# A change to a kernel

A Trainium2 kernel in Tile. Each change is traced through the code before it is run; then its result is given, and at the end why.

## The kernel

This version passes the check below. Lines that stand in the diff are not repeated here, as marked.

~~~python
import math
from contextlib import ExitStack
import concourse.bass as bass
import concourse.tile as tile
from concourse import mybir
from concourse._compat import with_exitstack
from concourse.masks import make_identity
F32 = mybir.dt.float32
F32R = mybir.dt.float32r
BF16 = mybir.dt.bfloat16
AF = mybir.ActivationFunctionType
ALU = mybir.AluOpType
AX = mybir.AxisListType
P = 128
NHEADS = 16
DK = 8
NG = 4
# ... lines 18 to 25 stand in the diff
DEN_MIN = 1e-9
JITTER2 = 0.02
@with_exitstack
def post_ln_layer(
    ctx: ExitStack,
    tc: tile.TileContext,
    x: bass.AP,
    wqT: bass.AP,
    bq: bass.AP,
    wkT: bass.AP,
    bk: bass.AP,
    wvT: bass.AP,
    bv: bass.AP,
    woT: bass.AP,
    bo: bass.AP,
    gateT: bass.AP,
    w1T: bass.AP,
    w2T: bass.AP,
    w3T: bass.AP,
    out: bass.AP,
):
    nc = tc.nc
    B, L, D = x.shape
    E, F = w1T.shape[1], w1T.shape[2]
    NT = L // P
    NFC = F // P
    SCALE = 1.0 / math.sqrt(DK)
    assert D == P and L == 512 and NT == 4
    const = ctx.enter_context(tc.tile_pool(name="const", bufs=1))
    work = ctx.enter_context(tc.tile_pool(name="work", bufs=2))
    small = ctx.enter_context(tc.tile_pool(name="small", bufs=2))
# ... lines 57 to 70 stand in the diff
    def load_x(b):
        xt = work.tile([P, NT, D], F32, tag="xt", name=f"xt{b}", bufs=3)
        nc.sync.dma_start(xt, x[b].rearrange("(p t) d -> p t d", t=NT))
        xts[b] = xt
    load_x(0)
    dense = const.tile([P, 4, D], F32, name="dense")
    for i, w in enumerate((wqT, wkT, wvT, woT)):
        nc.sync.dma_start(dense[:, i, :], w)
    gate = const.tile([P, E], F32, name="gate")
    nc.sync.dma_start(gate, gateT)
    bvb = const.tile([P, D], F32, name="bvb")
    nc.sync.dma_start(bvb, bv.partition_broadcast(P))
    bob = const.tile([P, D], F32, name="bob")
    nc.sync.dma_start(bob, bo.partition_broadcast(P))
    bqk = const.tile([P, 2], F32, name="bqk")
    for i, bias in enumerate((bq, bk)):
        nc.sync.dma_start(bqk[:, i : i + 1], bias.rearrange("(d o) -> d o", o=1))
    NOPS = 3
    qts, kts, mts = [], [], []
    for i in range(NOPS):
        qts.append(const.tile([P, 2, L], F32R, name=f"qt{i}"))
        kts.append(const.tile([P, 2, L], F32R, name=f"kt{i}"))
        mts.append(const.tile([P, 2, L], BF16, name=f"mt{i}"))
    ones_b = const.tile([P, P], BF16, name="ones_b")
    nc.gpsimd.memset(ones_b, 1.0)
    ident_b = const.tile([P, P], BF16, name="ident_b")
    nc.vector.tensor_copy(ident_b, ident)
    keymask = const.tile([P, 1], F32, name="keymask")
    nc.vector.memset(keymask, 1.0)
    nc.vector.memset(keymask[0:1, :], 0.0)
    vaugs = []
    for i in range(2):
        va = const.tile([P, NT, NHEADS, HV], F32, name=f"vaug{i}")
        nc.gpsimd.memset(va, 0.0)
        nc.gpsimd.memset(va[:, :, :, 16:18], 2.0)
        nc.vector.tensor_scalar(
            va[:, 0, :, 17:18], va[:, 0, :, 17:18], keymask, None, ALU.mult
        )
        vaugs.append(va)
    revidx = const.tile([P, E], F32, name="revidx")
    for e in range(E):
        nc.vector.memset(revidx[:, e : e + 1], float(E - e))
    mhalf = const.tile([P, NT], F32, name="mhalf")
    nc.vector.memset(mhalf, -0.5)
    WROW = 2 * F + NFC * D
    wcat = dram.tile([E * P, WROW], F32, name="wcat")
    def concat_weights():
        rows = wcat.rearrange("(e p) c -> p e c", p=P)
# ... lines 119 to 128 stand in the diff
        before, before, pattern=[[1, P]], compare_op=ALU.is_gt, fill=0.0, base=0,
        channel_multiplier=-1,
    )
    zeros = const.tile([P, 512], F32, name="zeros")
    nc.gpsimd.memset(zeros, 0.0)
    ones = const.tile([P, P], F32, name="ones")
    nc.gpsimd.memset(ones, 1.0)
    ones8 = const.tile([P, E], F32, name="ones8")
    nc.vector.memset(ones8, 1.0)
    zero8 = const.tile([P, E], F32, name="zero8")
# ... lines 139 to 145 stand in the diff
    pidx_i = const.tile([P, 1], mybir.dt.int32, name="pidx_i")
    nc.gpsimd.iota(pidx_i, pattern=[[0, 1]], base=0, channel_multiplier=1)
    pidx = const.tile([P, 1], F32, name="pidx")
# ... lines 149 to 155 stand in the diff
        for t in range(NT):
            nc.vector.bn_stats(st[:, t, :], z[:, t, :])
            if t % 2 == 1:
                yield None
        for t in range(NT):
            nc.vector.bn_aggr(mv[:, t, :], st[:, t, :])
        rs = small.tile([P, NT], F32, tag="lnrs", name=f"lnrs{tag}")
        nc.vector.tensor_scalar_add(rs, mv[:, :, 1], LN_EPS)
        nc.gpsimd.tensor_tensor(rs, rs, mhalf, ALU.pow)
        yield None
        yield None
        off = small.tile([P, NT], F32, tag="lnoff", name=f"lnoff{tag}")
        nc.vector.scalar_tensor_tensor(off, mv[:, :, 0], -1.0, rs, ALU.mult, ALU.mult)
        for t in range(NT):
            nc.scalar.activation(
                dst[:, t, :], z[:, t, :], AF.Identity, bias=off[:, t : t + 1],
# ... lines 172 to 182 stand in the diff
        xTs[b] = xT
        qkrows[b] = [
            dram.tile([NHEADS, HR, L], F32, tag=f"{n}row", name=f"{n}row{b}") for n in "qk"
# ... lines 186 to 193 stand in the diff
            nc.vector.scalar_tensor_tensor(
                lo, qk, bqk[:, i : i + 1], hi.bitcast(F32), ALU.add, ALU.subtract
            )
            for r, src in enumerate(((hi, lo, lo, hi), (hi, lo, hi, lo))[i]):
                nc.sync.dma_start(rows[:, DK * r : DK * r + DK, :], src.bitcast(F32))
    def values(b):
        yield ONE
        xt, xT = xts.pop(b), xTs.pop(b)
        xb = work.tile([P, NT, D], F32, tag="xb", name=f"xb{b}", bufs=3)
        nc.gpsimd.tensor_tensor(
# ... lines 204 to 215 stand in the diff
            bvb.rearrange("p (h d) -> p h d", d=DK).unsqueeze(1).to_broadcast([P, NT, NHEADS, DK]),
            ALU.add,
        )
        nc.gpsimd.tensor_copy(va[:, 1:NT, :, DK : 2 * DK], va[:, 1:NT, :, 0:DK])
        nc.vector.tensor_scalar(
            va[:, 0, :, DK : 2 * DK], va[:, 0, :, 0:DK], keymask, None, ALU.mult
        )
        xbs[b], vas[b] = xb, va
    def operands(b, half):
        return tuple(o[(2 * b + half) % NOPS] for o in (qts, kts, mts))
    def load_operands(b, half):
        for o, rows in zip(operands(b, half), qkrows[b]):
            nc.sync.dma_start(
                o.bitcast(F32),
                rows[8 * half : 8 * half + 8, :, :].rearrange("(s j) r l -> (j r) s l", j=4),
            )
    def maxima(b, n):
        half, s, t, m = n // 16, n // 8 % 2, n // 2 % 4, 1 - n % 2
# ... lines 234 to 248 stand in the diff
        pc = small.tile([P, NT, 4, NPC, 2], BF16, tag="pc", name=f"pc{b}_{half}")
        for r in range(NPC):
            nc.vector.tensor_copy(pc[:, :, :, r, :], nm)
            if r < NPC - 1:
                rest = small.tile([P, NT, 4, 2], F32, tag="rest", name=f"rest{b}_{half}_{r}")
                nc.vector.tensor_tensor(rest, nm, pc[:, :, :, r, :], ALU.subtract)
# ... lines 255 to 263 stand in the diff
        mT = work.tile([n, L], BF16, tag="mT", name=f"mT{b}_{half}", bufs=1)
        nc.scalar.copy(mT, pm[0:n, 0:L])
        mt = operands(b, half)[2]
        for j in range(4):
# ... lines 268 to 278 stand in the diff
                if first:
                    nc.tensor.matmul(
                        pc[:, u, :], ones_b[at : at + NPC, :], mt[at : at + NPC, g % 2, :],
                        start=True, stop=False,
                    )
                else:
                    nc.tensor.matmul(
                        pc[:, u, :], kt[at : at + HR, g % 2, c * P : (c + 1) * P],
                        qt[at : at + HR, g % 2, :], start=False, stop=True,
# ... lines 288 to 308 stand in the diff
            oTs[b, g] = oT
    def after_attention(b, grp):
        at = work.tile([P, NT, D], F32, tag="at", name=f"at{b}", bufs=1)
# ... lines 312 to 318 stand in the diff
        n = NT * NHEADS
        heads = aw.rearrange("p t h r -> p (t h) r")
        nc.vector.scalar_tensor_tensor(
            heads[:, :, 17], heads[:, :, 16], DEN_MIN, heads[:, :, 17], ALU.mult, ALU.max
        )
        den = small.tile([P, n, 2], F32, tag="den", name=f"den{b}")
        nc.vector.reciprocal(den, heads[:, :, 16:18])
        yield None
        both = work.tile([P, n, 2, DK], F32, tag="both", name=f"both{b}", bufs=1)
        nc.vector.tensor_tensor(
            both,
            heads[:, :, 0:16].rearrange("p h (s d) -> p h s d", d=DK),
            den.unsqueeze(3).to_broadcast([P, n, 2, DK]),
            ALU.mult,
        )
        nc.gpsimd.tensor_tensor(
            at.rearrange("p t (h d) -> p (t h) d", d=DK), both[:, :, 0, :], both[:, :, 1, :], ALU.add
# ... lines 336 to 352 stand in the diff
        )
# ... lines 354 to 376 stand in the diff
            self.oh = group.tile([P, SPG, 2 * NT, E], F32, tag="oh", name=f"oh{g}")
            self.count = zero8
    xgs = []
    for i in range(2):
        xgs.append(dram.tile([E * CAP, D], F32, name=f"xg{i}", bufs=1))
    CLEARS = 8
    def clear(i, part):
        rows = E * CAP // CLEARS
        wide = rows * D // P
        nc.sync.dma_start(
            xgs[i][part * rows : (part + 1) * rows, :]
            .rearrange("(p r) d -> p (r d)", p=P).rearrange("p (n c) -> p n c", c=512),
# ... lines 389 to 402 stand in the diff
        oh = grp.oh[:, i, :, :].rearrange("p (s t) e -> p s t e", s=2)
        ix = small.tile([P, 2, NT], F32, tag="ix", name=f"ix{b}")
        wide = [P, NT, E]
        for s in range(2):
            yield None
            if s == 1:
                nc.vector.scalar_tensor_tensor(
                    lg[:, 1, :, :], oh[:, 0, :, :], -BIG, lg[:, 0, :, :], ALU.mult, ALU.add
                )
            nc.vector.tensor_reduce(mx[:, s, :], lg[:, s, :, :], AX.X, ALU.max)
            eq = small.tile(wide, F32, tag="eq", name=f"eq{b}_{s}")
            nc.vector.tensor_tensor(
                eq, lg[:, s, :, :], mx[:, s, :].unsqueeze(2).to_broadcast(wide), ALU.is_equal
            )
            nc.vector.tensor_tensor(eq, eq, revidx.unsqueeze(1).to_broadcast(wide), ALU.mult)
            nc.vector.tensor_reduce(ix[:, s, :], eq, AX.X, ALU.max)
            nc.vector.tensor_tensor(
                oh[:, s, :, :], eq, ix[:, s, :].unsqueeze(2).to_broadcast(wide), ALU.is_equal
            )
        yield None
        ab = small.tile(wide, F32, tag="ab", name=f"ab{b}")
        nc.vector.scalar_tensor_tensor(
            ab, lg[:, 0, :, :], -1.0, lg[:, 0, :, :], ALU.mult, ALU.max
        )
        fac = small.tile([P, 2, NT, E], F32, tag="fac", name=f"fac{b}")
        for s in range(2):
            nc.vector.tensor_tensor(
                fac[:, s, :, :], ab, mx[:, s, :].unsqueeze(2).to_broadcast(wide), ALU.max
            )
        yield None
        dif = small.tile([P, 2 * NT, E], F32, tag="dif", name=f"dif{b}")
        nc.vector.tensor_tensor(
            dif,
            mx.rearrange("p s t -> p (s t)").unsqueeze(2).to_broadcast([P, 2 * NT, E]),
            lg.rearrange("p s t e -> p (s t) e"),
            ALU.subtract,
        )
        keep = small.tile([P, 2 * NT, E], F32, tag="keep", name=f"keep{b}")
        nc.vector.scalar_tensor_tensor(
            keep, fac.rearrange("p s t e -> p (s t) e"), JITTER2, dif, ALU.mult, ALU.is_ge
        )
        ez = small.tile([P, 2 * NT, E], F32, tag="ez", name=f"ez{b}")
        nc.scalar.activation(ez, dif, AF.Exp, scale=-1.0)
        yield None
        nc.vector.tensor_tensor(ez, ez, keep, ALU.mult)
        sm = small.tile([P, 2 * NT], F32, tag="sm", name=f"sm{b}")
        nc.vector.tensor_reduce(sm, ez, AX.X, ALU.add)
        nc.vector.reciprocal(sm, sm)
        nc.vector.scalar_tensor_tensor(
            ez, oh.rearrange("p s t e -> p (s t) e"), 0.5,
            sm.unsqueeze(2).to_broadcast([P, 2 * NT, E]), ALU.mult, ALU.mult,
        )
        nc.vector.tensor_reduce(
            grp.wts[:, i, :, :], ez.rearrange("p (s t) e -> p s t e", s=2), AX.X, ALU.add
        )
        sel = small.tile(wide, F32, tag="sel", name=f"sel{b}")
        nc.vector.tensor_tensor(sel, oh[:, 0, :, :], oh[:, 1, :, :], ALU.add)
# ... lines 460 to 468 stand in the diff
        rank = small.tile([P, NT + 1, E], F32, tag="rank", name=f"rank{b}")
        nc.vector.tensor_copy(rank[:, 0, :], grp.count)
        for t in range(NT):
            nc.vector.tensor_tensor(
                rank[:, t + 1, :], rank[:, t, :], pre[:, 1, t, :], ALU.add
            )
        grp.count = rank[:, NT, :]
        full = small.tile(wide, F32, tag="full", name=f"full{b}")
        nc.vector.tensor_tensor(
            full, rank[:, 0:NT, :], pre[:, 0, :, :], ALU.add
        )
        yield None
        own = small.tile([P, 2, NT, E], F32, tag="own", name=f"own{b}")
        for s in range(2):
# ... lines 483 to 489 stand in the diff
            for s in range(2):
# ... lines 491 to 506 stand in the diff
        end = small.tile([P, E], F32, tag="pl_end", name=f"pl_end{g}")
        nc.vector.tensor_tensor_scan(end, ones8, num, 0.0, ALU.mult, ALU.add)
# ... lines 509 to 636 stand in the diff
            for s in range(2):
# ... lines 638 to 644 stand in the diff
        xr = work.tile([P, NT, D], F32, tag="xr", name=f"xr{b}", bufs=1)
        nc.sync.dma_start(xr.rearrange("p t d -> p (t d)"), grp.x1[i])
        z = work.tile([P, NT, D], F32, tag="z", name=f"z2_{b}")
        for t in range(NT):
            w = grp.wts[:, i, :, t : t + 1]
            nc.vector.scalar_tensor_tensor(
                z[:, t, :], yt[:, 0, t, :], w[:, 0, :], xr[:, t, :], ALU.mult, ALU.add
            )
            nc.vector.scalar_tensor_tensor(
                z[:, t, :], yt[:, 1, t, :], w[:, 1, :], z[:, t, :], ALU.mult, ALU.add
            )
            if t % 2 == 1:
                yield None
        y = work.tile([P, NT, D], F32, tag="y", name=f"y{b}", bufs=1)
        yield from layernorm(y, z, f"f{b}")
        nc.sync.dma_start(out[b].rearrange("(p t) d -> p t d", t=NT), y)
# ... lines 661 to 667 stand in the diff
            self.gen = gen
# ... lines 669 to 674 stand in the diff
    def call(f, *args):
        yield None
        f(*args)
    for b in range(B):
        at = UNITS * b
        if b > 0:
            start(at - UNITS + 5, call(load_operands, b, 0))
            start(at - UNITS + 20, call(load_operands, b, 1))
            start(at - UNITS + 3, values(b))
        if b > 1:
            start(at - 2 * UNITS + 8, call(load_x, b))
            start(at - 2 * UNITS + 22, project(b))
    start(-LEAD + 1, call(load_x, 1))
    start(-LEAD + 4, project(1))
    start(-LEAD + 8, values(0))
    for part in range(CLEARS):
        start(-8 + 5 * part, call(clear, 0, part))
        start(2 * UNITS + 8 * part, call(clear, 1, part))
# ... lines 693 to 711 stand in the diff
            if ahead:
                pm = maxima(*divmod(turn + LEAD, UNITS))
            if now:
                exponentials(b, n, next(unit))
            if ahead:
                reduce_maxima(*pm)
                if (turn + LEAD) % 16 == 15:
                    gen = put_maxima((turn + LEAD) // UNITS, (turn + LEAD) % UNITS // 16)
                    active.insert(0, Steps(gen))
            while late:
# ... lines 722 to 732 stand in the diff
                    last_final = turn
# ... lines 734 to 746 stand in the diff
                        continue
# ... lines 748 to 761 stand in the diff
    ):
        everything()
def kernel(**inputs):
    import numpy as np
    import concourse.bacc as bacc
    from concourse.bass_utils import run_bass_kernel_spmd
    def lay(a, *perm):
        a = np.asarray(a)
        return np.ascontiguousarray(a.transpose(perm) if perm else a)
    g = {k: np.asarray(v) for k, v in inputs.items()}
    E, F, D = g["L0_ffn_w1"].shape
    laid = {
        "x": lay(g["L0_attn_x"]),
        "wqT": lay(g["L0_attn_Wq"], 1, 0), "bq": lay(g["L0_attn_bq"]),
        "wkT": lay(g["L0_attn_Wk"], 1, 0), "bk": lay(g["L0_attn_bk"]),
        "wvT": lay(g["L0_attn_Wv"], 1, 0), "bv": lay(g["L0_attn_bv"]),
        "woT": lay(g["L0_attn_Wo"], 1, 0), "bo": lay(g["L0_attn_bo"]),
        "gateT": lay(g["L0_ffn_gate_w"], 1, 0),
        "w1T": lay(g["L0_ffn_w1"], 2, 0, 1),
        "w2T": lay(g["L0_ffn_w2"].reshape(E, D, F // P, P), 3, 0, 2, 1),
        "w3T": lay(g["L0_ffn_w3"], 2, 0, 1),
    }
    nc = bacc.Bacc("TRN2", target_bir_lowering=False, num_devices=1)
    arrays, args = {}, []
    for name, a in laid.items():
        arrays[f"in_{name}"] = a
        args.append(
            nc.dram_tensor(f"in_{name}", a.shape, mybir.dt.from_np(a.dtype), kind="ExternalInput").ap()
        )
    args.append(nc.dram_tensor("out_0", laid["x"].shape, F32, kind="ExternalOutput").ap())
    with tile.TileContext(nc) as tc:
        post_ln_layer(tc, *args)
    r = run_bass_kernel_spmd(nc, [arrays], core_ids=[0])
    return r.results[0]["out_0"]
~~~

## The check

Each version is built for the chip and then run in the instruction-level simulator with its race detector on. The run must end, and the outputs must be finite and agree with the reference within bounds. A version can fail by a data race, a semaphore race, a deadlock, NaN or inf, wrong values, a read of memory that it has not written, or a refusal by the build. The simulator fills memory that was never written with NaN and refuses most reads of bytes that still belong to an earlier tile. Tile gives a tile its slot at its first write; tiles of one tag take their slots in the order in which the code first writes them, while other ready work may be reordered; a deadlock over slots is found when the kernel is built.

## Change 1, to the kernel above

~~~diff
--- before.py
+++ after.py
@@ -18,8 +18,8 @@
 HR = 32
 NPC = 3
 HV = 32
-SPG = 4
-NTOK = 256
+GROUPS = (3, 4, 4, 3, 2)
+SPG = max(GROUPS)
 BIG = 3.0e38
 LEAD = 20
 LN_EPS = 1e-5
@@ -57,14 +57,41 @@
     ps = ctx.enter_context(tc.tile_pool(name="ps", bufs=1, space=bass.MemoryType.PSUM))
     group = ctx.enter_context(tc.tile_pool(name="group", bufs=3))
     dram = ctx.enter_context(tc.tile_pool(name="dram", bufs=2, space=bass.MemoryType.DRAM))
-    homes = {"psc": ["psc"], "pmx": ["pmx", "psc"], "ph": ["ph"], "av": ["av"], "one": ["one"]}
-    def psum(kind, name, dtype=F32):
-        home = homes[kind]
-        home.append(home.pop(0))
-        shape = [P, 512] if kind in ("av", "one") else [P, 2, 512]
-        if dtype == BF16:
-            shape[-1] *= 2
-        return ps.tile(shape, dtype, tag=home[-1], name=name)
+    banks = ps.tile([P, 8, 512], F32, name="banks")
+    AV = 7
+    freed = {k: 0 for k in range(AV)}
+    held = []
+    dealt = [0]
+    def age(*ks):
+        return min(dealt[0] - freed[k] if k in freed else -1 for k in ks)
+    def take(k):
+        del freed[k]
+        return k
+    def release(*ks):
+        for k in ks:
+            assert k not in freed
+            freed[k] = dealt[0]
+    def pair_free():
+        return any(age(k, k + 1) >= 0 for k in (0, 2, 4))
+    def take_pair():
+        k = max((0, 2, 4), key=lambda k: age(k, k + 1))
+        assert age(k, k + 1) >= 0
+        return take(k), take(k + 1)
+    def pair(ks):
+        return banks[:, ks[0] : ks[1] + 1, :]
+    def one(dtype=F32):
+        def worth(k):
+            return age(k, k ^ 1) - 800 if k < 6 else min(age(k), 800)
+        k = max(sorted(freed), key=worth)
+        held.append(take(k))
+        bank = banks[:, k, :]
+        return bank if dtype == F32 else bank.bitcast(dtype)
+    def mm(out, lhsT, rhs, start=True, stop=True):
+        nc.tensor.matmul(out, lhsT, rhs, start=start, stop=stop)
+        dealt[0] += 2 * rhs.shape[-1]
+    def turned(out, src, identity):
+        nc.tensor.transpose(out, src, identity)
+        dealt[0] += P
     ident = const.tile([P, P], F32, name="ident")
     make_identity(nc, ident)
     xts = {}
@@ -119,10 +146,11 @@
         nc.sync.dma_start(rows[:, :, 0:F], w1T)
         nc.sync.dma_start(rows[:, :, F : 2 * F], w3T)
         nc.sync.dma_start(rows[:, :, 2 * F : WROW], w2T.rearrange("p e c d -> p e (c d)"))
+    def tiles_of(cap):
+        return 2 * cap // P + E - 1
     CAP = SPG * L
-    JT = CAP // NTOK
-    KT = 2 * CAP // NTOK + E - 1
-    SUB = NTOK // P
+    JT = CAP // P
+    KT = tiles_of(CAP)
     before = const.tile([P, P], F32, name="before")
     nc.gpsimd.memset(before, 1.0)
     nc.gpsimd.affine_select(
@@ -139,7 +167,7 @@
     nc.vector.memset(zero8, 0.0)
     edge = const.tile([P, JT], F32, name="edge")
     for j in range(JT):
-        nc.vector.memset(edge[:, j : j + 1], float(j * NTOK))
+        nc.vector.memset(edge[:, j : j + 1], float(j * P))
     kidx = const.tile([P, KT], F32, name="kidx")
     for k in range(KT):
         nc.vector.memset(kidx[:, k : k + 1], float(k))
@@ -149,7 +177,7 @@
     nc.vector.tensor_copy(pidx, pidx_i)
     def transposed(dst, src_tiles):
         for t, s in enumerate(src_tiles):
-            nc.tensor.transpose(dst[:, t * P : (t + 1) * P], s, ident)
+            turned(dst[:, t * P : (t + 1) * P], s, ident)
     def layernorm(dst, z, tag):
         st = small.tile([P, NT, 6], F32, tag="lnst", name=f"lnst{tag}")
         mv = small.tile([P, NT, 2], F32, tag="lnmv", name=f"lnmv{tag}")
@@ -172,11 +200,14 @@
                 scale=rs[:, t : t + 1],
             )
     ONE = "one"
+    PAIR = "pair"
+    TURN = "turn"
+    SCORE = 680
     qkrows, xTs, vas, xbs, nms, oTs = {}, {}, {}, {}, {}, {}
     def project(b):
         xt = xts[b]
         yield ONE
-        pt = psum("one", f"pxT{b}")
+        pt = one()
         transposed(pt, [xt[:, t, :] for t in range(NT)])
         xT = work.tile([P, L], F32, tag="xT", name=f"xT{b}", bufs=3)
         nc.scalar.copy(xT, pt)
@@ -186,8 +217,8 @@
         ]
         for i, rows in enumerate(qkrows[b]):
             yield ONE
-            qk = psum("one", f"pqk{b}_{i}")
-            nc.tensor.matmul(qk, dense[:, i, :], xT, start=True, stop=True)
+            qk = one()
+            mm(qk, dense[:, i, :], xT)
             hi = work.tile([P, L], F32R, tag=f"hi{i}", name=f"hi{i}_{b}", bufs=1)
             nc.scalar.activation(hi, qk, AF.Identity, bias=bqk[:, i : i + 1])
             lo = work.tile([P, L], F32R, tag=f"lo{i}", name=f"lo{i}_{b}", bufs=1)
@@ -204,12 +235,9 @@
             xb, xt, bob.unsqueeze(1).to_broadcast([P, NT, D]), ALU.add
         )
         va = vaugs[b % 2]
-        pv = psum("one", f"pv{b}")
-        for t in range(NT):
-            nc.tensor.matmul(
-                pv[:, t * D : (t + 1) * D], xT[:, t * P : (t + 1) * P], dense[:, 2, :],
-                start=True, stop=True,
-            )
+        pv = one()
+        for t in range(NT):
+            mm(pv[:, t * D : (t + 1) * D], xT[:, t * P : (t + 1) * P], dense[:, 2, :])
         nc.vector.tensor_tensor(
             va[:, :, :, 0:DK],
             pv.rearrange("p (t h d) -> p t h d", t=NT, d=DK),
@@ -234,15 +262,18 @@
         qt, kt, _ = operands(b, half)
         if n % 16 == 0:
             nms[b, half] = small.tile([P, NT, 2, 4], F32, tag="nm", name=f"nm{b}_{half}")
-        pm = psum("pmx", f"pmx{b}_{n}")
+        ks = take_pair()
+        pm = pair(ks)
         for u in range(2):
             at = slice(HR * (2 * m + u), HR * (2 * m + u + 1))
             nc.tensor.matmul(
                 pm[:, u, :], qt[at, s, t * P : (t + 1) * P], kt[at, s, :], start=True, stop=True
             )
-        return pm, nms[b, half][:, t, s, 2 * m : 2 * m + 2]
-    def reduce_maxima(pm, nm):
-        nc.vector.tensor_reduce(nm, pm, AX.X, ALU.max, negate=True)
+        dealt[0] += SCORE // 2
+        return ks, nms[b, half][:, t, s, 2 * m : 2 * m + 2]
+    def reduce_maxima(ks, nm):
+        nc.vector.tensor_reduce(nm, pair(ks), AX.X, ALU.max, negate=True)
+        release(*ks)
     def put_maxima(b, half):
         yield None
         nm = nms.pop((b, half)).rearrange("p t s j -> p t j s")
@@ -255,9 +286,9 @@
                 nm = rest
         yield ONE
         n = 8 * NPC
-        pm = psum("one", f"pnm{b}_{half}", BF16)
-        for t in range(NT):
-            nc.tensor.transpose(
+        pm = one(BF16)
+        for t in range(NT):
+            turned(
                 pm[0:n, t * P : (t + 1) * P],
                 pc[:, t, :, :, :].rearrange("p j r s -> p (j r s)"), ident_b,
             )
@@ -268,11 +299,12 @@
             nc.sync.dma_start(
                 mt[HR * j : HR * j + NPC, :, :], mT[2 * NPC * j : 2 * NPC * (j + 1), :]
             )
-    exs, avs = {}, {}
+    exs = {}
     def scores(b, n):
         g, c, m = n // 8, n // 2 % 4, n % 2
         qt, kt, mt = operands(b, g // 2)
-        pc = psum("psc", f"psc{b}_{n}")
+        ks = take_pair()
+        pc = pair(ks)
         for first in (True, False):
             for u in range(2):
                 at = HR * (2 * m + u)
@@ -288,21 +320,22 @@
                     )
             if first:
                 yield
-        yield pc
-    def exponentials(b, n, pc):
+        dealt[0] += SCORE // 2
+        yield ks
+    def exponentials(b, n, ks):
         ex = work.tile([P, 2, L], F32, tag="ex", name=f"ex{b}_{n}", bufs=4)
-        nc.scalar.activation(ex, pc, AF.Exp, scale=SCALE)
+        nc.scalar.activation(ex, pair(ks), AF.Exp, scale=SCALE)
+        release(*ks)
         exs[b, n] = ex
     def weighted(b, n):
         g, c = n // 8, n // 2 % 4
-        if c == 0:
-            avs[b] = psum("av", f"av{b}_{g}")
-        av, ex = avs[b], (exs.pop((b, n)), exs.pop((b, n + 1)))
+        av, ex = banks[:, AV, :], (exs.pop((b, n)), exs.pop((b, n + 1)))
         for j in range(4):
             nc.tensor.matmul(
                 av[32 * j : 32 * j + 32, :], vas[b][:, c, 4 * g + j, :], ex[j // 2][:, j % 2, :],
                 start=(c == 0), stop=(c == NT - 1),
             )
+        dealt[0] += 2 * L
         if c == NT - 1:
             oT = work.tile([P, L], F32, tag="oT", name=f"oT{b}_{g}", bufs=5)
             nc.scalar.copy(oT, av)
@@ -312,7 +345,7 @@
         aw = work.tile([P, NT, NHEADS, HV], F32, tag="aw", name=f"aw{b}", bufs=1)
         for t in range(NT):
             yield ONE
-            po = psum("one", f"po{b}_{t}")
+            po = one()
             transposed(po, [oTs[b, g][:, t * P : (t + 1) * P] for g in range(NG)])
             nc.scalar.copy(aw[:, t, :, :], po.rearrange("p (h r) -> p h r", r=HV))
         yield None
@@ -336,17 +369,14 @@
         )
         yield None
         yield ONE
-        pa = psum("one", f"pat{b}")
+        pa = one()
         transposed(pa, [at[:, t, :] for t in range(NT)])
         aT = work.tile([P, L], F32, tag="aT", name=f"aT{b}", bufs=1)
         nc.scalar.copy(aT, pa)
         yield ONE
-        pa = psum("one", f"pa{b}")
-        for t in range(NT):
-            nc.tensor.matmul(
-                pa[:, t * D : (t + 1) * D], aT[:, t * P : (t + 1) * P], dense[:, 3, :],
-                start=True, stop=True,
-            )
+        pa = one()
+        for t in range(NT):
+            mm(pa[:, t * D : (t + 1) * D], aT[:, t * P : (t + 1) * P], dense[:, 3, :])
         z = work.tile([P, NT, D], F32, tag="z", name=f"z{b}")
         nc.vector.tensor_tensor(
             z, pa.rearrange("p (t d) -> p t d", d=D), xbs.pop(b), ALU.add
@@ -354,23 +384,25 @@
         yield None
         x1 = work.tile([P, NT, D], F32, tag="x1", name=f"x1_{b}")
         yield from layernorm(x1, z, f"a{b}")
-        nc.sync.dma_start(grp.x1[b % SPG], x1.rearrange("p t d -> p (t d)"))
+        nc.sync.dma_start(grp.x1[b - grp.first], x1.rearrange("p t d -> p (t d)"))
         yield ONE
-        px = psum("one", f"px1{b}")
+        px = one()
         transposed(px, [x1[:, t, :] for t in range(NT)])
         x1T = work.tile([P, L], F32, tag="x1T", name=f"x1T{b}", bufs=1)
         nc.scalar.copy(x1T, px)
         yield from route(b, x1, x1T, grp)
-        if b % SPG == SPG - 1:
+        if b == grp.first + grp.size - 1:
             yield None
             plan(grp)
             ready.append(grp)
     class Group:
         def __init__(self, g):
-            self.g = g
+            self.g, self.size, self.first = g, GROUPS[g], sum(GROUPS[:g])
+            self.cap = self.size * L
+            self.tiles = tiles_of(self.cap)
             self.puts = f"puts{g}"
-            self.xg = xgs[g % 2]
-            self.yg = dram.tile([KT * NTOK, D], F32, tag="yg", name=f"yg{g}")
+            self.xg = xgs[g % 2][0 : E * self.cap, :]
+            self.yg = dram.tile([KT * P, D], F32, tag="yg", name=f"yg{g}")
             self.x1 = dram.tile([SPG, P, NT * D], F32, tag="x1d", name=f"x1d{g}", bufs=3)
             self.wts = group.tile([P, SPG, 2, NT], F32, tag="wts", name=f"wts{g}")
             self.rank = group.tile([P, SPG, 2, NT], F32, tag="rk", name=f"rk{g}")
@@ -389,14 +421,11 @@
             zeros.unsqueeze(1).to_broadcast([P, wide // 512, 512]),
         )
     def route(b, x1, x1T, grp):
-        i = b % SPG
+        i = b - grp.first
         yield ONE
-        pg = psum("one", f"pg{b}")
-        for t in range(NT):
-            nc.tensor.matmul(
-                pg[:, t * E : (t + 1) * E], x1T[:, t * P : (t + 1) * P], gate,
-                start=True, stop=True,
-            )
+        pg = one()
+        for t in range(NT):
+            mm(pg[:, t * E : (t + 1) * E], x1T[:, t * P : (t + 1) * P], gate)
         lg = small.tile([P, 2, NT, E], F32, tag="lg", name=f"lg{b}")
         nc.scalar.copy(lg[:, 0, :, :], pg[:, 0 : NT * E].rearrange("p (t e) -> p t e", e=E))
         mx = small.tile([P, 2, NT], F32, tag="mx", name=f"mx{b}")
@@ -460,9 +489,9 @@
         yield ONE
         flat = sel.rearrange("p t e -> p (t e)")
         n = NT * E
-        pk = psum("one", f"prk{b}")
-        nc.tensor.matmul(pk[:, 0:n], before, flat, start=True, stop=True)
-        nc.tensor.matmul(pk[:, n : 2 * n], ones, flat, start=True, stop=True)
+        pk = one()
+        mm(pk[:, 0:n], before, flat)
+        mm(pk[:, n : 2 * n], ones, flat)
         pre = small.tile([P, 2, NT, E], F32, tag="pre", name=f"pre{b}")
         nc.scalar.copy(pre, pk[:, 0 : 2 * n].rearrange("p (s t e) -> p s t e", s=2, e=E))
         yield None
@@ -483,7 +512,9 @@
             nc.vector.tensor_tensor(own[:, s, :, :], oh[:, s, :, :], full, ALU.mult)
         nc.vector.tensor_reduce(grp.rank[:, i, :, :], own, AX.X, ALU.add)
         slot = small.tile([P, 2, NT], F32, tag="slot", name=f"slot{b}")
-        nc.vector.tensor_scalar(slot, ix, -float(CAP), float(E * CAP), ALU.mult, ALU.add)
+        nc.vector.tensor_scalar(
+            slot, ix, -float(grp.cap), float(E * grp.cap), ALU.mult, ALU.add
+        )
         sloti = small.tile([P, 2, NT], mybir.dt.int32, tag="sloti", name=f"sloti{b}")
         nc.vector.tensor_tensor(sloti, slot, grp.rank[:, i, :, :], ALU.add)
         for t in range(NT):
@@ -491,16 +522,17 @@
                 put = nc.gpsimd.indirect_dma_start(
                     out=grp.xg, out_offset=bass.IndirectOffsetOnAxis(ap=sloti[:, s, t : t + 1], axis=0),
                     in_=x1[:, t, :], in_offset=None,
-                    bounds_check=E * CAP - 1, oob_is_err=True,
+                    bounds_check=E * grp.cap - 1, oob_is_err=True,
                 )
                 tc.declare_no_dep(put.ins, group=grp.puts, reason="rows of different tokens")
                 tc.add_to_no_dep_group(grp.puts, put.ins)
     def plan(grp):
         g, I32 = grp.g, mybir.dt.int32
+        JT, KT = grp.cap // P, grp.tiles
         full = small.tile([P, E, JT], F32, tag="pl_full", name=f"pl_full{g}")
         nc.vector.tensor_tensor(
             full, grp.count.unsqueeze(2).to_broadcast([P, E, JT]),
-            edge.unsqueeze(1).to_broadcast([P, E, JT]), ALU.is_gt,
+            edge[:, 0:JT].unsqueeze(1).to_broadcast([P, E, JT]), ALU.is_gt,
         )
         num = small.tile([P, E], F32, tag="pl_num", name=f"pl_num{g}")
         nc.vector.tensor_reduce(num, full, AX.X, ALU.add)
@@ -509,128 +541,114 @@
         past = small.tile([P, KT, E], F32, tag="pl_past", name=f"pl_past{g}")
         wide = [P, KT, E]
         nc.vector.tensor_tensor(
-            past, kidx.unsqueeze(2).to_broadcast(wide), end.unsqueeze(1).to_broadcast(wide), ALU.is_ge
+            past, kidx[:, 0:KT].unsqueeze(2).to_broadcast(wide), end.unsqueeze(1).to_broadcast(wide), ALU.is_ge
         )
         ek = small.tile([P, KT], F32, tag="pl_ek", name=f"pl_ek{g}")
         nc.vector.tensor_reduce(ek, past, AX.X, ALU.add)
         nc.vector.tensor_tensor(past, past, num.unsqueeze(1).to_broadcast(wide), ALU.mult)
         jk = small.tile([P, KT], F32, tag="pl_jk", name=f"pl_jk{g}")
         nc.vector.tensor_reduce(jk, past, AX.X, ALU.add)
-        nc.vector.tensor_tensor(jk, kidx, jk, ALU.subtract)
+        nc.vector.tensor_tensor(jk, kidx[:, 0:KT], jk, ALU.subtract)
         nc.vector.tensor_scalar_min(ek, ek, float(E - 1))
         nc.vector.tensor_scalar_min(jk, jk, float(JT - 1))
         grp.wrow = group.tile([P, KT], I32, tag="wrow", name=f"wrow{g}")
         nc.vector.tensor_scalar(grp.wrow, ek, float(P), pidx, ALU.mult, ALU.add)
         nc.vector.tensor_scalar(jk, jk, float(P), pidx, ALU.mult, ALU.add)
         grp.xrow = group.tile([P, KT], I32, tag="xrow", name=f"xrow{g}")
-        nc.vector.scalar_tensor_tensor(grp.xrow, ek, float(CAP // SUB), jk, ALU.mult, ALU.add)
+        nc.vector.scalar_tensor_tensor(grp.xrow, ek, float(grp.cap), jk, ALU.mult, ALU.add)
         first = small.tile([P, E], F32, tag="pl_first", name=f"pl_first{g}")
         nc.vector.tensor_tensor(first, end, num, ALU.subtract)
-        nc.vector.tensor_scalar_mul(first, first, float(NTOK))
-        n = SPG * 2 * NT
+        nc.vector.tensor_scalar_mul(first, first, float(P))
+        n = grp.size * 2 * NT
         base = small.tile([P, n, E], F32, tag="pl_base", name=f"pl_base{g}")
         nc.vector.tensor_tensor(
-            base, grp.oh.rearrange("p i q e -> p (i q) e"),
+            base, grp.oh[:, 0 : grp.size, :, :].rearrange("p i q e -> p (i q) e"),
             first.unsqueeze(1).to_broadcast([P, n, E]), ALU.mult,
         )
         back = small.tile([P, n], F32, tag="pl_back", name=f"pl_back{g}")
         nc.vector.tensor_reduce(back, base, AX.X, ALU.add)
         grp.yrow = group.tile([P, SPG, 2, NT], I32, tag="yrow", name=f"yrow{g}")
         nc.vector.tensor_tensor(
-            grp.yrow.rearrange("p i s t -> p (i s t)"), back,
-            grp.rank.rearrange("p i s t -> p (i s t)"), ALU.add,
+            grp.yrow[:, 0 : grp.size, :, :].rearrange("p i s t -> p (i s t)"), back,
+            grp.rank[:, 0 : grp.size, :, :].rearrange("p i s t -> p (i s t)"), ALU.add,
         )
     def fetch(grp, k):
         g = grp.g
-        ws = work.tile([P, WROW], F32, tag="ws", name=f"ws{g}_{k}", bufs=4)
+        ws = work.tile([P, WROW], F32, tag="ws", name=f"ws{g}_{k}", bufs=6)
         nc.gpsimd.indirect_dma_start(
             out=ws, out_offset=None, in_=wcat,
             in_offset=bass.IndirectOffsetOnAxis(ap=grp.wrow[:, k : k + 1], axis=0),
             bounds_check=E * P - 1, oob_is_err=True,
         )
-        xs = work.tile([P, NTOK], F32, tag="xs", name=f"xs{g}_{k}", bufs=4)
+        xs = work.tile([P, D], F32, tag="xs", name=f"xs{g}_{k}", bufs=4)
         nc.gpsimd.indirect_dma_start(
-            out=xs, out_offset=None, in_=grp.xg.rearrange("(r i) d -> r (i d)", i=SUB),
+            out=xs, out_offset=None, in_=grp.xg,
             in_offset=bass.IndirectOffsetOnAxis(ap=grp.xrow[:, k : k + 1], axis=0),
-            bounds_check=E * CAP // SUB - 1, oob_is_err=True,
+            bounds_check=E * grp.cap - 1, oob_is_err=True,
         )
         return ws, xs
     def experts(grp):
-        g = grp.g
-        got, xsTs, hTs, fTs = {}, {}, {}, {}
-        def up(k, fp):
-            ws = got[k][0]
-            ph = psum("ph", f"ph{g}_{k}_{fp}")
-            for s in range(2):
-                for i in range(2):
-                    f = s * F + (2 * fp + i) * P
-                    nc.tensor.matmul(
-                        ph[:, s, i * NTOK : (i + 1) * NTOK], ws[:, f : f + P], xsTs[k],
-                        start=True, stop=True,
+        g, KT = grp.g, grp.tiles
+        got, xsTs, hTs = {}, {}, {}
+        def up(k, s, ks):
+            for c in range(NFC):
+                if c == NFC // 2:
+                    yield None
+                f = s * F + c * P
+                mm(banks[:, ks[s], c * P : (c + 1) * P], got[k][0][:, f : f + P], xsTs[k])
+        def activate(k, ks):
+            th = work.tile([P, 512], F32, tag="th", name=f"th{g}_{k}", bufs=2)
+            nc.scalar.activation(th, banks[:, ks[0], :], AF.Tanh, scale=0.5)
+            hTs[k] = work.tile([P, 512], F32, tag="hT", name=f"hT{g}_{k}", bufs=4)
+            def rest():
+                nc.vector.scalar_tensor_tensor(th, th, 1.0, banks[:, ks[0], :], ALU.add, ALU.mult)
+                nc.vector.tensor_tensor(hTs[k], th, banks[:, ks[1], :], ALU.mult)
+                release(*ks)
+            return rest
+        def down_and_turn(j, k):
+            pt = one()
+            yx = work.tile([P, 2, D], F32, tag="yx", name=f"yx{g}_{k}", bufs=3)
+            lo, hi = 0 if j >= 0 else 1, 2 if k < KT else 1
+            if k < KT:
+                turned(pt[:, D : 2 * D], got[k][1], ident)
+                xsTs[k] = yx[:, 1, :]
+            if j >= 0:
+                ws, hT = got.pop(j)[0], hTs.pop(j)
+                for c in range(NFC):
+                    mm(
+                        pt[:, 0:D], hT[:, c * P : (c + 1) * P],
+                        ws[:, 2 * F + c * D : 2 * F + (c + 1) * D],
+                        start=(c == 0), stop=(c == NFC - 1),
                     )
-            th = work.tile([P, 512], F32, tag="th", name=f"th{g}_{k}_{fp}", bufs=2)
-            nc.scalar.activation(th, ph[:, 0, :], AF.Tanh, scale=0.5)
-            hT = work.tile([P, 512], F32, tag="hT", name=f"hT{g}_{k}_{fp}", bufs=4)
-            hTs[k, fp] = hT
-            def rest():
-                nc.vector.scalar_tensor_tensor(th, th, 1.0, ph[:, 0, :], ALU.add, ALU.mult)
-                nc.vector.tensor_tensor(hT, th, ph[:, 1, :], ALU.mult)
-            late.append(rest)
-        def down_and_turn(j, k):
-            pt = psum("one", f"pd{g}_{j}_{k}")
-            if k < KT:
-                xs = got[k][1]
-                transposed(pt[:, NTOK:], [xs[:, i * D : (i + 1) * D] for i in range(SUB)])
+            nc.scalar.copy(
+                yx[:, lo:hi, :], pt[:, lo * D : hi * D].rearrange("p (s d) -> p s d", d=D)
+            )
             if j >= 0:
-                ws = got.pop(j)[0]
-                for f in range(NFC):
-                    nc.tensor.matmul(
-                        pt[:, 0:NTOK], ws[:, 2 * F + f * D : 2 * F + (f + 1) * D],
-                        hTs[j, f // 2][:, f % 2 * NTOK : (f % 2 + 1) * NTOK],
-                        start=(f == 0), stop=(f == NFC - 1),
-                    )
-                fTs[j] = work.tile([P, NTOK], F32, tag="fT", name=f"fT{g}_{j}")
-                nc.scalar.copy(fTs[j], pt[:, 0:NTOK])
-            if k < KT:
-                xsTs[k] = work.tile([P, NTOK], F32, tag="xsT", name=f"xsT{g}_{k}")
-                nc.scalar.copy(xsTs[k], pt[:, NTOK:])
-        def give(k):
-            pf = psum("one", f"pf{g}_{k}")
-            fT = fTs.pop(k)
-            transposed(pf, [fT[:, i * P : (i + 1) * P] for i in range(SUB)])
-            ys = work.tile([P, NTOK], F32, tag="ys", name=f"ys{g}_{k}")
-            nc.scalar.copy(ys, pf[:, 0:NTOK])
-            nc.sync.dma_start(
-                grp.yg[k * NTOK : (k + 1) * NTOK, :].rearrange("(p i) d -> p (i d)", i=SUB), ys
-            )
-        AHEAD = 2
+                nc.sync.dma_start(grp.yg[j * P : (j + 1) * P, :], yx[:, 0, :])
         for k in range(AHEAD):
             got[k] = fetch(grp, k)
         for _ in range(WAIT):
-            yield None
+            yield TURN
         yield ONE
         down_and_turn(-1, 0)
-        for k in range(KT):
-            yield None
-            up(k, 0)
-            yield ONE
-            down_and_turn(k - 1, k + 1)
-            if k + AHEAD < KT:
-                got[k + AHEAD] = fetch(grp, k + AHEAD)
-            yield None
-            up(k, 1)
-            if k > 0:
+        for k in range(KT + 2):
+            if k < KT:
+                yield PAIR
+                ks = take_pair()
+                yield from up(k, 0, ks)
+                rest = activate(k, ks)
+            if k > 1 or k + 1 < KT:
                 yield ONE
-                give(k - 1)
-        yield None
-        yield ONE
-        down_and_turn(KT - 1, KT)
-        yield None
-        yield ONE
-        give(KT - 1)
+                down_and_turn(k - 2, k + 1)
+            if k < KT:
+                yield None
+                yield from up(k, 1, ks)
+                late.append(rest)
+                if k + AHEAD < KT:
+                    got[k + AHEAD] = fetch(grp, k + AHEAD)
         finished.append(grp)
     def finish(grp, i):
-        b = grp.g * SPG + i
+        b = grp.first + i
         yield None
         yt = work.tile([P, 2, NT, D], F32, tag="yt", name=f"yt{b}", bufs=1)
         for t in range(NT):
@@ -638,7 +656,7 @@
                 nc.gpsimd.indirect_dma_start(
                     out=yt[:, s, t, :], out_offset=None, in_=grp.yg,
                     in_offset=bass.IndirectOffsetOnAxis(ap=grp.yrow[:, i, s, t : t + 1], axis=0),
-                    bounds_check=KT * NTOK - 1, oob_is_err=True,
+                    bounds_check=KT * P - 1, oob_is_err=True,
                 )
         for _ in range(4):
             yield None
@@ -661,7 +679,10 @@
     ready, finished, finishing, late = [], [], [], []
     UNITS = 32
     WAIT = 8
-    steps = WAIT + 4 * KT + 4
+    AHEAD = 3
+    CHAIN = 28
+    BASE = 1450
+    TILE = 12 * 2 * P + P
     grps, active, begun, finals, running = {}, [], {}, [], []
     class Steps:
         def __init__(self, gen):
@@ -669,6 +690,8 @@
             self.more()
         def more(self):
             self.need = next(self.gen, "end")
+            while held:
+                release(held.pop())
             return self.need != "end"
     def start(turn, gen):
         begun.setdefault(turn, []).append(gen)
@@ -693,19 +716,19 @@
     start(UNITS + 16, call(concat_weights))
     def everything():
         for gen in (project(0),):
-            for _ in gen:
+            gen = Steps(gen)
+            while gen.more():
                 pass
         for half in range(2):
             load_operands(0, half)
-        turn, due, last_final = -LEAD, 0.0, -UNITS
-        while turn < UNITS * B + 2 or active or running or finishing or ready:
+        turn, last_final = -LEAD, -UNITS
+        end = UNITS * B
+        while turn < end + 2 or active or running or finishing or ready or late:
             b, n = divmod(turn, UNITS)
-            now, ahead = 0 <= turn < UNITS * B, turn + LEAD < UNITS * B
-            if turn == 0:
-                homes["pmx"].remove("psc")
-            if turn == UNITS * B + 2:
-                homes["ph"] += ["psc", "pmx"]
-                homes["one"] += ["av"]
+            now, ahead = 0 <= turn < end, turn + LEAD < end
+            if turn == end + 2:
+                release(AV)
+            before_turn = dealt[0]
             if now:
                 unit = scores(b, n)
                 next(unit)
@@ -722,11 +745,11 @@
                 late.pop(0)()
             active.extend(Steps(gen) for gen in begun.pop(turn, []))
             if n == 2 and 0 < b <= B:
-                g = (b - 1) // SPG
-                if (b - 1) % SPG == 0:
+                g = next(g for g in range(len(GROUPS)) if b <= sum(GROUPS[: g + 1]))
+                if g not in grps:
                     grps[g] = Group(g)
                 active.append(Steps(after_attention(b - 1, grps[g])))
-            if finishing and (turn - last_final >= UNITS - 4 or turn >= UNITS * B):
+            if finishing and (turn - last_final >= UNITS - 10 or turn >= end):
                 if not any(gen in active for gen in finals):
                     finals.append(Steps(finishing.pop(0)))
                     active.append(finals[-1])
@@ -734,13 +757,10 @@
             if not running and ready:
                 grp = ready.pop(0)
                 running.append(Steps(experts(grp)))
-                span = UNITS * SPG + (16 if grp.g == B // SPG - 2 else -2)
-                due = 0.0
-            tile_step = False
-            if running:
-                due += 1.0 if turn >= UNITS * B else steps / span
-                tile_step = due >= 1.0
-            taken = tile_step and running[0].need == ONE
+                last = grp.first + grp.size + (GROUPS[grp.g + 1] if grp.g + 1 < len(GROUPS) else 0)
+                until = UNITS * last + CHAIN
+                left = grp.tiles * TILE
+            taken = False
             for gen in list(active):
                 if gen.need == ONE:
                     if taken:
@@ -748,14 +768,28 @@
                     taken = True
                 if not gen.more():
                     active.remove(gen)
-            if n % 2 == 1 and 1 < turn <= UNITS * B + 1:
+            if n % 2 == 1 and 1 < turn <= end + 1:
                 weighted(*divmod(turn - 3, UNITS))
-            if tile_step:
-                due -= 1.0
-                if not running[0].more():
-                    running.pop()
-                    grp = finished.pop()
-                    finishing.extend(finish(grp, i) for i in range(SPG))
+            if running:
+                goal = BASE + left / max(until - turn, 1) if turn < end else 2 * TILE
+                first = True
+                while running and (first or dealt[0] - before_turn < goal):
+                    gen, at = running[0], dealt[0]
+                    if gen.need == PAIR and (late if turn < end + 2 else not pair_free()):
+                        break
+                    if gen.need == TURN and not first:
+                        break
+                    if dealt[0] - before_turn >= goal and gen.need != TURN:
+                        break
+                    first = False
+                    if not gen.more():
+                        running.pop()
+                        grp = finished.pop()
+                        finishing.extend(finish(grp, i) for i in range(grp.size))
+                    left -= dealt[0] - at
+                    if turn >= end + 2:
+                        while late:
+                            late.pop(0)()
             turn += 1
     with tc.manual_schedule(
         engines={mybir.EngineType.PE, mybir.EngineType.DVE, mybir.EngineType.Activation}
~~~

### Trace

1. The hunks, in order.
   - Constants: `NTOK = 256` goes; `GROUPS = (3, 4, 4, 3, 2)`; `SPG` stays 4.
   - PSUM: per-tag tiles become one `banks` tile [P, 8, 512] F32 with a free list (`take_pair`, `one`, `release`, `held`).
   - `CAP`, `JT`, `KT`, `edge`, `kidx`: 128-token tiles.
   - `project`, `values`, `maxima`, `scores`, `exponentials`, `weighted`, `after_attention`, `route`: use the new banks; `i = b - grp.first`.
   - `Group`: `size`, `first`, `cap`, `tiles`, `xg` slice, `yg` rows.
   - `plan`: per-group `JT`, `KT`; partial `oh`, `rank`, `yrow`.
   - `fetch`: `ws` goes from bufs=4 to bufs=6; `xs` [P, D], bufs=4.
   - `experts`: tags `fT`, `xsT`, `ys` go; `yx` [P, 2, D], bufs=3, arrives.
   - Driver: `Steps.more` releases `held`; pacing follows `dealt`; `AV` is released at `end + 2`.

2. PSUM size. `banks` takes 8 x 2048 = 16384 bytes per partition, exactly eight banks, and the `ps` pool has nothing else. `AV = 7` is outside `freed`, whose keys are 0 to 6.

3. Can `take_pair` find no pair? In a turn `scores` takes one, `maxima` another, and `experts` may hold one from the previous turn: three pairs, six banks, with bank 6 left. `exponentials` and `reduce_maxima` release two; `late.pop(0)()` runs `rest`, whose `release(*ks)` frees the third. The next experts pair needs `late` empty. Ones taken in a step return by `while held`. From `end + 2`, `late` is emptied after each step. The free list never runs dry.

4. Does a released bank reach its next matmul before its reader is done? The free list is only Python order; the accesses go to a single tile, and Tile adds the semaphores for same-bank accesses by two engines. `rest` reads `banks[:, ks[0], :]` and is traced before `release(*ks)`, so the next writer is traced later and depends on it. `weighted` rewrites bank 7 after `nc.scalar.copy(oT, av)`, also traced first.

5. Accumulation bits. In `down_and_turn` the transpose writes columns 128:256 before the four-matmul group writes 0:128 of the same bank. The group's first matmul has `start=True`; no other write to that bank falls inside the group. The Trainium skill's PSUM page says a first matmul clears bits and not data, so the transposed columns survive. In `up` each matmul starts and stops alone. Scores use two banks, one group each.

6. Groups by hand. sum(GROUPS) = 16. At b = 3, `b <= sum(GROUPS[:1]) = 3` gives g = 0, batch 2, index 2, and `b == grp.first + grp.size - 1` fires `plan`. At b = 4, g = 1, first = 3. At b = 16, g = 4, batch 15, index 1. For size 3, `plan` reads `oh` and `rank` only over 0:3, and `finish` reads `yrow` only for i < 3. The unwritten quarter is not read.

7. Rows of `xg`. Cap is 1536, 2048, 2048, 1536, 1024. `xrow = ek*cap + jk*P + pidx` has its maximum at (E-1)*cap + cap - 1, inside the bound. The parts of buffer 1 are cleared at turns 64 to 120, before group 1's first route after turn 130. Other rows hold finite older tokens whose outputs no `yrow` names.

8. Does a later group's `yg` get its first writer before the last reader of the `yg` two groups earlier? Group 2 starts near turn 380; group 0's three finishes start near 252, 274 and 296. Group 4 becomes ready after 514 plus its attention steps and then waits eight turns, while group 2's finishes, started near 476 and freed of the spacing at 512, end around 540. No inversion shows.

9. `yx` has bufs=3: `xsTs[k+1]` comes from `down_and_turn(k-2, k+1)` and is last read by `up(k+1, 1)`. One further allocation falls in that time, so the slot holds. `hT` at bufs=4 covers the lag of two. `got` holds k-2 to k+2 when `fetch` for k+3 makes the sixth, after `pop(k-2)` was traced; six `ws` slots suffice.

10. Those six slots cost space. `NFC` is 4 (`12 * 2 * P` counts eight up and four down matmuls, and the old `up` covers f = 0..3), so F = 512 and `WROW` = 1024 + 512 = 1536, or 6144 bytes. Per partition, `work` in bytes is: xt 6144, xT 6144, hi/lo 8192, xb 6144, mT 1024, ex 16384, oT 10240, at 2048, aw 8192, both 4096, aT 2048, z 4096, x1 4096, x1T 2048, ws 36864, xs 2048, th 4096, hT 8192, yx 3072, yt 4096, xr 2048, y 2048. Sum: 143360.

11. `const`: ident 512, dense 2048, gate 32, bvb and bob 1024, bqk 8, qt/kt/mt 30720, ones_b and ident_b 512, vaug 16384, zeros 2048, before and ones 1024, and the small vectors with `edge` 64 and `kidx` 156: about 54656. This takes E = 8, as the names `ones8` and `zero8` suggest; the shape itself is not printed.

12. `small`, two slots: about 7064 each with `pl_past` 39*8*4 = 1248, `pl_base` 1024, `pl_full` 512, `den` 512; 14128 together. `group`, three slots of 1720: 5160. Total: 143360 + 54656 + 14128 + 5160 = 217304, before padding.

13. The Trainium skill's SBUF page gives 224 KiB active and about 208 KiB usable after the descriptor scratch: 212992 bytes. The same sum for the earlier version is work 136192, const about 54560, small 12336, group 4776: 207864, which fits with about 5100 to spare. The change adds 12288 for `ws` and 3072 for `yx`, saves 2048 on `xs` and 6144 on the removed tags, and adds about 2270 in small tables: 9440. The new total is about 4300 over. Padding and tiles on omitted lines can only add.

14. Operand check: bf16 transposes go to `bank.bitcast(BF16)`, dtype matching the input; the DRAM sides of the indirect DMAs start at row 0. No further fault shows.

15. Weighing: the bank free list is the riskiest new access and closes by traced order. The one finding is SBUF space, which meets allocation before any run. It rests on E = 8 and a usable size near 208 KiB; with E = 4 it would fit. The forecast is a refusal by the build for lack of space.

Verdict before the run: the build refuses it (chance of passing: 27 in 100).

### Result

The version was refused by the build.

~~~text
ValueError: Not enough space for pool "group" with 5.0625 kb per partition, max_allocated=0 in MemoryType.SB. There was 0.46875 kb per partition left
  Pool allocated at kernel.py:58
  line 827, in kernel: post_ln_layer(tc, *args)
~~~

## Trying a fix

Step 13 found it. Pool "group" asks 5.0625 kb with 0.46875 kb left, a shortfall of 4.59375 kb, or 4704 bytes. The change's `bufs=6` on `ws` costs 6144 bytes a slot. Five slots cover the tiles k-1 to k+3, because `got.pop(j)` precedes the fetch of k+3.

~~~diff
--- before.py
+++ after.py
@@ -575,5 +575,5 @@
     def fetch(grp, k):
         g = grp.g
-        ws = work.tile([P, WROW], F32, tag="ws", name=f"ws{g}_{k}", bufs=6)
+        ws = work.tile([P, WROW], F32, tag="ws", name=f"ws{g}_{k}", bufs=5)
         nc.gpsimd.indirect_dma_start(
             out=ws, out_offset=None, in_=wcat,
~~~

One slot less frees 6144 bytes against 4704 missing, leaving about 1440 for the last SBUF pool. The fetch of k+3 reuses the slot of k-2, whose down matmuls are traced earlier, so no slot cycle arises. A hidden fault may remain: near the end of a group, `down_and_turn(KT - 1, ...)` could share a turn with the last `late.append(rest)` and read `hT` unwritten. The pacing makes that unlikely. Chance of passing: 82 in 100.

The patched version passed the check.

The run confirms that five `ws` slots fit beside the pool `group` and that the build finds no slot deadlock; the patched version was not run on a chip. The patch cures the fault. It gives up the sixth slot, so the fetch of k+3 waits for the last use of tile k-2. The pass does not prove the feared order of `late.append(rest)` and the last `down_and_turn` impossible at other sizes. No printed place shows another line to mend.

## Why change 1 failed

The deciding rule is the builder's space limit, as the message reports it: in this kernel all slots of all SBUF pools, which are open together, are laid side by side, each tile padded, and the last pool met the limit. The Trainium skill's SBUF page gives about 208 KiB usable per partition, which agrees with the estimate. Before the change, `bufs=4` with `AHEAD = 2` kept `ws` small enough to fit.

On a chip. The build refuses this version, so no program exists and nothing reaches a chip.

The trace in hindsight. The forecast was right, and steps 10 to 13 decided it. The sum in step 13 is 4312 bytes over, where the message shows 4704. Part of the gap is padding: `wrow` and `xrow` of 156 bytes each take 160, which turns step 12's 5160 for `group` into 5184.

Step 9 is false in "fetch for k+3 makes the sixth, after `pop(k-2)` was traced". After the pop four remain, k-1 to k+2, and the fetch makes the fifth.

The doubt over E in step 15 is settled: E = 8 gives exactly the size that the message states for the pool. The patched version keeps the bank free list of steps 3 and 4 unchanged, and the check found no fault in it.

To carry over. When a change adds tiles, widens them or deepens their `bufs` in a nearly full SBUF, add up every pool in bytes with padding. For an added slot, count the live tiles at the write to see whether it is needed.
